# A change to a kernel

A Trainium2 kernel in raw Bass. Each change is traced through the code before it is run; then its result is given, and at the end why.

## The inputs

From the reference program:

~~~python
kernel_name = 'mk_lm_tower_d4_tok_ids1024_r4_240512'
~~~

The reference program's inputs, by name, type and shape:

~~~text
x: int32 [32, 128]
L0_tok_emb: float32 [768, 112]
L0_tok_proj_w: float32 [256, 112]
L0_attn_g_ln: float32 [256]
L0_attn_Wq: float32 [256, 256]
L0_attn_Wkv: float32 [256, 512]
L0_attn_Wo: float32 [256, 256]
L0_ffn_w_freq_real: float32 [256, 256]
L0_ffn_w_freq_imag: float32 [256, 256]
L0_ffn_bias: float32 [256]
L1_attn_in_proj_w: float32 [1024, 256]
L1_attn_conv_w: float32 [512, 64, 4]
L1_attn_conv_b: float32 [512]
L1_attn_ln_g: float32 [512]
L1_attn_ln_b: float32 [512]
L1_attn_fc_w: float32 [256, 512]
L1_attn_fc_b: float32 [256]
L1_attn_cproj_w: float32 [512, 256]
L1_attn_cproj_b: float32 [512]
L1_attn_out_w: float32 [256, 512]
L1_ffn_w_gate: float32 [768, 256]
L1_ffn_w_up: float32 [768, 256]
L1_ffn_w_down: float32 [256, 768]
L2_attn_Wq: float32 [256, 256]
L2_attn_Wk: float32 [256, 256]
L2_attn_Wv: float32 [256, 256]
L2_attn_Wo: float32 [256, 256]
L2_attn_W_gamma: float32 [16]
L2_attn_b_gamma: float32 [16]
L2_attn_W_lambda: float32 [16]
L2_attn_b_lambda: float32 [16]
L2_ffn_w_gate: float32 [704, 256]
L2_ffn_w_up: float32 [704, 256]
L2_ffn_w_down: float32 [256, 704]
L3_attn_in_proj_w: float32 [768, 256]
L3_attn_conv_w: float32 [512, 1, 4]
L3_attn_conv_b: float32 [512]
L3_attn_x_proj_w: float32 [128, 512]
L3_attn_dt_proj_w: float32 [512, 512]
L3_attn_dt_proj_b: float32 [512]
L3_attn_A_log: float32 [512, 64]
L3_attn_D: float32 [512]
L3_attn_out_proj_w: float32 [256, 512]
L3_ffn_router_w: float32 [256, 14]
L3_ffn_w1: float32 [14, 256, 512]
L3_ffn_b1: float32 [14, 512]
L3_ffn_w2: float32 [14, 512, 256]
L3_ffn_b2: float32 [14, 256]
~~~

## The kernel

This version passes the check below. Parts that the changes do not touch are left out, as marked.

~~~python
from contextlib import ExitStack
import numpy as np
import concourse.bass as bass
from concourse import mybir
F32 = mybir.dt.float32
BF16 = mybir.dt.bfloat16
I32 = mybir.dt.int32
I16 = mybir.dt.int16
U16 = mybir.dt.uint16
ALU = mybir.AluOpType
ACT = mybir.ActivationFunctionType
AX = mybir.AxisListType
RMAX = bass.bass_isa.ReduceOp.max
P = 128
SEQS = 32
D = 256
GT = 4
TOK = GT * P
NG = SEQS // GT
KD = D // P
HEADS, DH = 16, 16
BUCKETS, HASH = 768, 112
INNER = 512
CI = INNER // P
TAPS = 4
PAD = P + TAPS - 1
FFN1 = 768
FFN2 = 704
EXPERTS, FE = 14, 512
ETILES = SEQS + EXPERTS - 1
ROWS = ETILES * P
MASKED = -1.0e30
ROUND = 1.5 * 2.0 ** 23
CREDIT = 64
class Fillings:
    def __init__(self):
        self.base = [CREDIT] * 8
    def stage(self, names, loops):
        uses = [len(names[b::8]) for b in range(8)]
        st = Stage({n: i for i, n in enumerate(names)}, list(self.base), uses)
        self.base = [a + loops * u for a, u in zip(self.base, uses)]
        return st
class Stage:
    def __init__(self, index, base, uses):
        self.index, self.base, self.uses = index, base, uses
    def bank(self, name):
        return self.index[name] % 8
    def nth(self, name, g):
        i = self.index[name]
        return g * self.uses[i % 8] + (self.base[i % 8] + i // 8 + 1)
class Signal:
    def __init__(self, sem, per):
        self.sem, self.per = sem, per
    def at(self, g, n):
        return g * self.per + (2 * self.per + n)
def back_by(g, m, n, per):
    return (g, m - n + 1) if m >= n else (g - 1, m - n + per + 1)
class Chain:
    def __init__(self, eng, sem):
        self.eng, self.sem, self.n, self.local, self.turns, self.g, self.per = eng, sem, 0, 0, 1, None, 0
    def loop(self, g, per, turns):
        self.n += self.local
        self.g, self.per, self.turns, self.local = g, per, turns, 0
    def end(self):
        assert self.local == self.per, (self.local, self.per)
        self.n += self.turns * self.per
        self.g, self.local = None, 0
    def did(self, ins):
        ins.then_inc(self.sem, 1)
        self.local += 1
    def value(self):
        return self.n + self.local if self.g is None else self.g * self.per + (self.n + self.local)
    def wait(self):
        self.eng.wait_ge(self.sem, self.value())
def fill_names(*parts):
    out = []
    for p in parts:
        if isinstance(p, tuple):
            out += [f"{p[0]}{i}" for i in range(p[1])]
        else:
            out += p if isinstance(p, list) else [p]
    return out
def build(nc, T, out, last_stage=99):
    ctx = ExitStack()
    with ctx:
        def sb(name, shape, dt=F32):
            return ctx.enter_context(nc.sbuf_tensor(name, shape, dt))
        def sem(name):
            return ctx.enter_context(nc.semaphore(name))
        signals = []
        def signal(name, per):
            s = Signal(sem(name), per)
            signals.append(s)
            return s
        H = sb("residual", [P, SEQS, D])
# ... lines 96 to 102 left out
        PS = ctx.enter_context(nc.psum_tensor("ps", [P, 8, 512], F32))
        IDENT = consts[:, 0:P]
        INCL = consts[:, P:2 * P]
        AFTER = consts[:, 2 * P:3 * P]
        DECAY = consts[:, 3 * P:4 * P]
        MASK_QK = masks[:, 0, :]
        MASK_ST = masks[:, 1, :]
        def cut(region, *shapes):
            at, views = 0, []
            for shape in shapes:
                n = int(np.prod(shape))
                v = region[:, at:at + n]
                if len(shape) == 2:
                    v = v.rearrange("p (a b) -> p a b", a=shape[0])
                elif len(shape) == 3:
                    v = v.rearrange("p (a b c) -> p a b c", a=shape[0], b=shape[1])
                views.append(v)
                at += n
            assert at <= region.shape[1], (at, region.shape)
            return views
        XN, XT = cut(work, (GT, D), (KD, TOK))
# ... lines 124 to 139 left out
        fill = Fillings()
        ENGINES = 5
        def opened(pe, st, name, g):
            b = st.bank(name)
            pe.wait_ge(bank_free[b], st.nth(name, g) - 1)
            return PS[:, b, :]
        def filled(eng, st, name, g):
            b = st.bank(name)
            eng.wait_ge(bank_full[b], st.nth(name, g))
            return PS[:, b, :]
        def full(st, name):
            return bank_full[st.bank(name)]
        def free(st, name):
            return bank_free[st.bank(name)]
        def read_by_pe(eng, st, name, g):
            eng.wait_ge(bank_full[st.bank(name)], st.nth(name, g))
        carried = [0]
        def carry(act):
            carried[0] += 1
            act.activation(scratch[:, carried[0] % 32:carried[0] % 32 + 1], minus_half[:, 0:1], ACT.Copy)
        def end_stage(eng, n):
            eng.drain().then_inc(stage_done, 1)
            eng.wait_ge(stage_done, ENGINES * n)
        def stored(eng, st, name, g):
            eng.wait_ge(bank_free[st.bank(name)], st.nth(name, g))
        def ln_stats(v, group, n, mul=1.0, add=1e-5):
            v.wait_ge(xn_ready, n)
            v.wait_ge(rstd_ready, n)
            for j in range(GT):
                v.bn_stats(stats[:, j, :], H[:, group * GT + j, :]).then_inc(ln_chain, 1)
            v.wait_ge(ln_chain, n * 8 + 4)
            v.memset(small[:, 254:255], 0.0)
            for j in range(GT):
                v.bn_aggr(moments[:, j, :], stats[:, j, :]).then_inc(ln_chain, 1)
            v.wait_ge(ln_chain, n * 8 + 8)
            v.tensor_scalar(varb, moments[:, :, 1], mul, add, ALU.mult, ALU.add).then_inc(moments_ready, 1)
        def ln_apply(v, group, n, dst=None):
            v.wait_ge(rstd_ready, n + 1)
            for j in range(GT):
                ins = v.tensor_scalar(XN[:, j, :] if dst is None else dst[:, j, :], H[:, group * GT + j, :],
                                      moments[:, j, 0:1], rstd[:, j:j + 1], ALU.subtract, ALU.mult)
            ins.then_inc(xn_ready, 1)
        def ln_rstd(pool, n):
            pool.wait_ge(moments_ready, n + 1)
            pool.tensor_tensor(rstd, varb, minus_half, ALU.pow).then_inc(rstd_ready, 1)
        def keep_warm(pe, ps, n):
            for _ in range(n):
                pe.matmul(ps.rearrange("p (m k) -> p m k", m=4), identb[:, :],
                          identb[:, :].unsqueeze(1).to_broadcast([P, 4, P]), start=True, stop=True)
        def transpose_xn(pe, st, g, n, ready=None):
            pe.wait_ge(ready or xn_ready, n + 1)
            for k in range(KD):
                ps = opened(pe, st, f"xt{k}", g)
                for j in range(GT):
                    mm = pe.transpose(ps[:, j * P:(j + 1) * P], XN[:, j, k * P:(k + 1) * P], IDENT)
                mm.then_inc(full(st, f"xt{k}"), 1)
        def store_xt(act, st, g, last_use):
            read_by_pe(act, st, last_use, g - 1)
            for k in range(KD):
                act.activation(XT[:, k, :], filled(act, st, f"xt{k}", g), ACT.Copy) \
                   .then_inc(free(st, f"xt{k}"), 1)
        def residual(v, st, g, prefix):
            for j in range(2):
                ps = filled(v, st, f"{prefix}{j}", g)
                h = H[:, bass.ds(g * GT + 2 * j, 2), :]
                v.tensor_tensor(h, ps.rearrange("p (a b) -> p a b", a=2), h, ALU.add) \
                 .then_inc(free(st, f"{prefix}{j}"), 1)
        def matmuls(pe, out_ap, pairs):
            for i, (w, x) in enumerate(pairs):
                mm = pe.matmul(out_ap, w, x, start=(i == 0), stop=(i == len(pairs) - 1))
            return mm
        def channels(pe, st, prefix, g, W, X, n, width=P):
            for m in range(n):
                ps = opened(pe, st, f"{prefix}{m}", g)
                matmuls(pe, ps, [(W[:, k, m * P:(m + 1) * P], X[:, k, :]) for k in range(X.shape[1])]) \
                    .then_inc(full(st, f"{prefix}{m}"), 1)
        def tokens(pe, st, prefix, g, X, W):
            for m in range(2):
                ps = opened(pe, st, f"{prefix}{m}", g)
                for j in range(2):
                    t = 2 * m + j
                    mm = matmuls(pe, ps[:, j * D:(j + 1) * D],
                                 [(X[:, k, t * P:(t + 1) * P], W[:, k, :]) for k in range(X.shape[1])])
                mm.then_inc(full(st, f"{prefix}{m}"), 1)
        tok = fill.stage(fill_names("t", ("h", 2)), NG)
        TP, = cut(regionA, (D,))
        E4 = rest[:, 0:2 * 16 * HASH].rearrange("p (s k n) -> p s k n", s=2, k=16)
        E1 = rest[:, 4000:4000 + 4 * HASH].rearrange("p (a b) -> p a b", a=4)
        ET = rest[:, 5000:5000 + TOK]
        HX = rest[:, 6000:6000 + 12 * 32].bitcast(I32).rearrange("p (a b) -> p a b", a=12)
        IDS = rest[:, 6500:6500 + 96].bitcast(I32).rearrange("p (a b) -> p a b", a=3)
        KI = rest[:, 6600:6600 + 8 * 32].bitcast(I32).rearrange("p (a b) -> p a b", a=8)
        HASHES = small[:, 48:48 + 128].bitcast(I32).rearrange("p (a b) -> p a b", a=4)
        ids_loaded, ids_cleared = sem("ids_loaded"), sem("ids_cleared")
        hash_pool, hash_dve = sem("hash_pool"), sem("hash_dve")
        rows_gathered = [sem("rows_gathered0"), sem("rows_gathered1")]
        index_ready = sem("index_ready")
        INDEX = rest[:, 7000:7032].bitcast(I32).rearrange("p (s h j) -> p s h j", s=2, h=4)
        rows_summed = signal("rows_summed", 1)
        four = lambda f, b: [f"{f}{b}_{m}" for m in range(4)]
        a0 = fill.stage(fill_names(("xt", 2), ("q", 4), ("k", 4), ("v", 2), four("s", 0), four("s", 1),
                                   four("pt", 0), four("s", 2), "pv0", four("pt", 1), four("s", 3), "d0", "pv1",
                                   four("pt", 2), "d1", "pv2", four("pt", 3), "d2", "pv3", "d3", ("w", 2)), NG)
        WQ, WK, WO, WV = cut(regionB, (KD, 512), (KD, 512), (4, D), (KD, D))
        GLN = small[:, 200:202]
        QT, KB, V1, SD, PT, OS, RC, OT, TO_HEAD = cut(rest, (4, TOK), (4, 4 * TOK), (GT * HEADS, 32), (8, 4 * P),
                                                  (8, 4 * P), (2, 4 * P), (2, 4 * P), (4, TOK), (P,))
        KB = KB.rearrange("p m (r t) -> p m r t", r=4)
        MX = small[:, 176:192]
        weights_scaled = sem("weights_scaled")
        max_ready = signal("max_ready", 4)
        probs_ready = signal("probs_ready", 4)
        heads_ready = signal("heads_ready", 4)
        pads0 = sem("pads0")
        v_ones = sem("v_ones")
        f0p = fill.stage(fill_names(("a", 2), ("b", 2), ("m", 2)), 1)
        f0 = fill.stage(fill_names(("xt", 2), ("w", 2)), NG)
        COS, SIN, NSIN, WR, WI, AT, BT = cut(rest, (KD, D), (KD, D), (KD, D), (KD, D), (KD, D), (KD, D), (KD, D))
        FBIAS, = cut(regionA[:, 256:512], (D,))
        FM, = cut(regionA[:, 512:1024], (KD, D))
# ... lines 260 to 263 left out
        WIN, CONV, WFC, WCP, WOUT = cut(regionB, (KD, 2 * INNER), (CI, TAPS * P), (CI, D), (KD, INNER), (CI, D))
        HT, GATE, HG, Z, ZT, ROWB, ONES, MEANW = cut(rest, (CI, GT * PAD), (CI, TOK), (CI, TOK), (GT, D), (KD, TOK),
                                                     (D,), (P,), (D,))
        HT = HT.rearrange("p c (s t) -> p c s t", s=GT)
        LNB_ROWS = cut(rest[:, 2096:2096 + CI * P], (CI, P))[0]
        L1V = small[:, 200:220]
        FCB = cut(regionA[:, 1024:1280], (D,))[0]
# ... lines 271 to 284 left out
        RAW_U, RAW_G, RAW_D = cut(RAW1, (C1, D), (C1, D), (KD, FFN1))
        BLK_M, BLK_S, BLK_I = cut(rest[:, 4608:4608 + 3 * 144], (144,), (144,), (144,))
        UQ = rest[:, 0:12288].bitcast(I16).rearrange("p (g m t) -> p g m t", g=NG, m=C1)
        GQ = rest[:, 12288:24576].bitcast(I16).rearrange("p (g m t) -> p g m t", g=NG, m=C1)
        SG, SQ, TB = cut(rest[:, 24576:28952], (2, TOK), (2, TOK // 2), (2, TOK))
        SQ = rest[:, 24576 + 1024:24576 + 1536].bitcast(U16).rearrange("p (a t) -> p a t", a=2)
        OI = XN.rearrange("p a b -> p (a b)")[:, 0:512].bitcast(I16).rearrange("p (a t) -> p a t", a=2)
        OB1 = XT
        OQ = rest[:, 24576:24576 + C1 * TOK].rearrange("p (a b) -> p a b", a=C1)
# ... lines 294 to 297 left out
        PMAX, GMAX = stat1[:, 192:194], stat1[:, 194:196]
# ... lines 299 to 307 left out
        sig_used, products, quant_out = signal("sig_used", C1), signal("products", C1), signal("quant_out", C1)
        sigmoids3, t_ready, tq_ready, o_ready = (signal("sigmoids3", C1), signal("t_ready", C1),
                                                 signal("tq_ready", C1), signal("o_ready", C1))
        o_int, oi_ready, oq_ready = signal("o_int", C1), signal("oi_ready", C1), signal("oq_ready", C1)
        Q15 = 1.0 / 32767.0
        x_fills, a_fills = (lambda b: [f"x{b}_{m}" for m in range(4)]), (lambda b: [f"a{b}_{m}" for m in range(4)])
        l2 = fill.stage(fill_names(("xt", 2), ("k", 2), ("q", 4), ("v", 4), a_fills(0), "rt", x_fills(0),
                                   x_fills(1), a_fills(1), "y0", x_fills(2), a_fills(2), "y1",
                                   x_fills(3), a_fills(3), "y2", "y3", ("w", 2)), NG)
        WQ2, WV2, WO2, WK2 = cut(regionB, (KD, 512), (KD, 512), (4, D), (KD, D))
        QD, VT2, KS, KP, SQK, DD, PM, OT2, SMALL2, STARTS, ROWS_OF, RT, PARTS = cut(
            rest, (4, 4 * TOK), (4, TOK), (GT, D), (GT * HEADS, 32), (GT, D), (8, 4 * P), (8, 4 * P), (4, TOK),
            (1000,), (4 * P,), (HEADS * P // 2,), (GT * P // 2,), (GT * 3 * HEADS // 2,))
        QD = QD.rearrange("p m (r t) -> p m r t", r=4)
        ROWS_OF = ROWS_OF.bitcast(BF16).rearrange("p (h s) -> p h s", h=HEADS)
        RT = RT.bitcast(BF16).rearrange("p (b t) -> p b t", b=GT)
        PARTS = PARTS.bitcast(BF16).rearrange("p (b i h) -> p b i h", b=GT, i=3)
        NH = GT * HEADS
        SSQ, KSUM, RNORM, KBAR, ZZ, SIG2, RHO, REST2, KF, HALF64, VEC2, SAME_HEAD = cut(
            SMALL2, (NH,), (NH,), (NH,), (NH,), (2 * NH,), (2 * NH,), (NH,), (NH,), (NH,), (NH,), (4 * HEADS,),
            (HEADS,))
        spread_ready, pads2 = sem("spread_ready"), sem("pads2")
        l2_cleared = sem("l2_cleared")
        norm2_ready, rnorm_ready = signal("norm2_ready", 1), signal("rnorm_ready", 1)
# ... lines 332 to 338 left out
        HF = FFN2 // 2
        C2 = 6
        LAST = FFN2 - (C2 - 1) * P
# ... lines 342 to 349 left out
        HTT = rest[:, 2816:2816 + 2 * C2 * P].rearrange("p (a c t) -> p a c t", a=2, c=C2)
# ... lines 351 to 366 left out
        TU = 3
        me = fill.stage(fill_names(("ex", TU), ("eh", TU), ("et", TU), ("eo", TU)), ETILES // TU)
        W1E, W2E = rest[:, 14600:14600 + EXPERTS * KD * FE], rest[:, 0:EXPERTS * CI * D]
        NE = SEQS * EXPERTS
# ... lines 371 to 373 left out
        CMP = CMP.rearrange("p a b -> p (a b)").rearrange("p (t e) -> p t e", e=EXPERTS)
# ... lines 375 to 379 left out
        SUMS, WTOK = stat1[:, 96:128], stat1[:, 128:160]
        POS = INTS[:, 0:32].bitcast(I32)
        INDEX3 = INTS[:, 32:40].bitcast(I32).rearrange("p (s j) -> p s j", s=2)
        IONE = INTS[:, 40:44].bitcast(I32)
        NTI = INTS[:, 44:58].bitcast(I32)
        TEI = INTS[:, 60:60 + ETILES].bitcast(I32)
        POSF = INTS[:, 110:142]
        OHT = INTS[:, 150:150 + ETILES]
        YB = work[:, 0:2 * GT * D].rearrange("p (s j n) -> p s j n", s=2, j=GT)
        xs = nc.dram_tensor("expert_rows", [ROWS, D], F32, kind="Internal").ap()
        ys = nc.dram_tensor("expert_outputs", [ROWS, D], F32, kind="Internal").ap()
# ... lines 391 to 403 left out
        def load_padded(sp, q, k, n, cleared):
            sp.wait_ge(cleared, 1)
            for i in range(KD):
                for dst, name in (q, k):
                    sp.dma_start(dst[:, i, :].rearrange("p (h c) -> p h c", h=HEADS)[:, :, 0:DH],
                                 T[name][i * P:(i + 1) * P, :].rearrange("p (h c) -> p h c", h=HEADS)) \
                      .then_inc(w_loaded[n], 16)
        def load_rows_padded(sp, dst, name, n):
            rows = T[name].rearrange("(m r c) n -> r c m n", m=4, r=4)
            for r in range(4):
                sp.dma_start(dst[32 * r:32 * r + DH, :, :], rows[r]).then_inc(w_loaded[n], 16)
# ... lines 415 to 429 left out
        def _(sp):
# ... lines 431 to 482 left out
            for e in range(EXPERTS):
                sp.dma_start(W1E[:, e * KD * FE:(e + 1) * KD * FE].rearrange("p (k n) -> p k n", k=KD),
                             T["w1"][e].rearrange("(k p) n -> p k n", p=P)).then_inc(w_loaded[8], 16)
            sp.wait_ge(zeros_ready, 1)
            xz = xs.rearrange("(p r) n -> p (r n)", p=P)
# ... lines 488 to 501 left out
            with sp.Fori(0, ETILES // TU) as i:
                for u in range(TU):
                    read_by_pe(sp, me, f"ex{u}", i - 1)
                    sp.dma_start(PX[:, u, :], xs[bass.ds((i * TU + u) * P, P), :]).then_inc(x_loaded[u], 16)
            end_stage(sp, 10)
            with sp.Fori(0, NG) as g:
                sp.wait_ge(out_ready.sem, out_ready.at(g, 1))
                sp.dma_start(out[bass.ds(g * GT, GT), :, :].rearrange("b p d -> p b d"),
                             H[:, bass.ds(g * GT, GT), :]).then_inc(out_stored, 16)
            sp.wait_ge(out_stored, 16 * NG)
        @block.gpsimd
        def _(pool):
# ... lines 514 to 544 left out
                                E4[:, s, 4 * j + h, :], None, T["emb"],
                                bass.IndirectOffsetOnAxis(INDEX[:, s, h, j:j + 1], 0)).then_inc(rows_gathered[s], 16)
            end_stage(pool, 1)
            ln_rstd(pool, 0)
            for m in range(4):
                pool.memset(KB[:, m, :, :], 0.0).then_inc(pads0, 1)
            with pool.Fori(0, NG) as g:
                def normalise(b):
                    stored(pool, a0, f"d{b}", g)
                    stored(pool, a0, f"pv{b}", g)
                    read_by_pe(pool, a0, "w1", g - 1)
                    pool.tensor_tensor(OT[:, :, b * P:(b + 1) * P], OS[:, b % 2, :].rearrange("p (m t) -> p m t", m=4),
                                       RC[:, b % 2, :].rearrange("p (m t) -> p m t", m=4), ALU.mult) \
                        .then_inc(heads_ready.sem, 1)
                normalise(0)
                normalise(1)
                ln_rstd(pool, g + 1)
# ... lines 562 to 581 left out
            end_stage(pool, 5)
            pool.memset(HALF64, -0.5)
            ln_rstd(pool, 35)
            for m in range(4):
                pool.memset(QD[:, m, :, :], 0.0).then_inc(pads2, 1)
            pool.memset(KP, 0.0).then_inc(pads2, 1)
            with pool.Fori(0, NG) as g:
                pool.wait_ge(norm2_ready.sem, norm2_ready.at(g, 1))
                pool.tensor_tensor(RNORM, SSQ, HALF64, ALU.pow).then_inc(rnorm_ready.sem, 1)
                ln_rstd(pool, g + 36)
            end_stage(pool, 6)
            pool.memset(RAW2[:, 0:2 * C2 * D], 0.0).then_inc(raw2_cleared, 1)
            ln_rstd(pool, 44)
# ... lines 595 to 608 left out
            def scatter(g, s):
                pool.wait_ge(rows_ready, g + 1)
                pool.tensor_tensor(INDEX3[:, s, :], POS[:, bass.ds(g * GT, GT)], IONE, ALU.mult).then_inc(index_set, 1)
                pool.wait_ge(index_set, g + 2)
                pool.tensor_tensor(small[:, 255:256], minus_half[:, 0:1], minus_half[:, 0:1], ALU.mult)
                for j in range(GT):
                    pool.indirect_dma_start(xs, bass.IndirectOffsetOnAxis(INDEX3[:, s, j:j + 1], 0), XN[:, j, :],
                                            None).then_inc(rows_scattered, 16)
# ... lines 617 to 636 left out
        def _(act):
# ... lines 638 to 647 left out
            with act.Fori(0, NG) as g:
                store_xt(act, a0, g, "v1")
                read_by_pe(act, a0, "s3_3", g - 1)
                for m in range(4):
                    act.activation(QT[:, m, :], filled(act, a0, f"q{m}", g), ACT.Copy).then_inc(free(a0, f"q{m}"), 1)
                act.wait_ge(pads0, 4)
                for m in (2, 3):
                    ps = filled(act, a0, f"k{m}", g)
# ... lines 656 to 665 left out
                def exps(b):
                    for m in range(4):
                        stored(act, a0, f"s{b}_{m}", g)
                    sd = SD[:, 4 * (b % 2):4 * (b % 2) + 4, :]
                    act.activation(sd, sd, ACT.Exp, scale=DH ** -0.5).then_inc(probs_ready.sem, 1)
                def store_pt(b):
                    if b >= 2:
                        read_by_pe(act, a0, f"pv{b - 2}", g)
                    for m in range(4):
                        act.activation(PT[:, 4 * (b % 2) + m, :], filled(act, a0, f"pt{b}_{m}", g), ACT.Copy) \
                           .then_inc(free(a0, f"pt{b}_{m}"), 1)
                def store_pv(b):
                    act.wait_ge(heads_ready.sem, heads_ready.at(*back_by(g, b, 2, 4)))
                    act.activation(OS[:, b % 2, :], filled(act, a0, f"pv{b}", g), ACT.Copy) \
                       .then_inc(free(a0, f"pv{b}"), 1)
# ... lines 681 to 762 left out
            with act.Fori(0, NG) as g:
# ... lines 764 to 769 left out
                read_by_pe(act, l2, "a3_3", g - 1)
                act.wait_ge(pads2, 4)
                for m in range(4):
                    ps = filled(act, l2, f"q{m}", g)
# ... lines 774 to 779 left out
                        act.wait_ge(gates_in.sem, gates_in.at(g, 1))
                        act.activation(SIG2, ZZ, ACT.Sigmoid).then_inc(gates_out.sem, 1)
                    act.activation(VT2[:, m, :], filled(act, l2, f"v{m}", g), ACT.Copy).then_inc(free(l2, f"v{m}"), 1)
                read_by_pe(act, l2, "x3_3", g - 1)
                ps = filled(act, l2, "rt", g)[0:3 * HEADS, :].rearrange("p (b t) -> p b t", b=GT)
                act.activation(RT[0:3 * HEADS, :, 1:P], ps[:, :, 1:P], ACT.Copy).then_inc(free(l2, "rt"), 1)
                read_by_pe(act, l2, "w1", g - 1)
                for b in range(GT):
                    act.activation(OT2[:, :, b * P:(b + 1) * P],
                                   filled(act, l2, f"y{b}", g).rearrange("p (m t) -> p m t", m=4), ACT.Copy) \
                       .then_inc(free(l2, f"y{b}"), 1)
            end_stage(act, 6)
            for k in range(KD):
                for half in range(2):
                    n = 384 if half == 0 else FFN2 - 384
                    for i, W in enumerate((WU2, WG2)):
                        f = f"wt{4 * i + 2 * k + half}"
# ... lines 797 to 807 left out
                def silus(b):
                    act.wait_ge(silu_free.sem, silu_free.at(*back_by(g, b, 2, GT)))
                    for i, f in enumerate("ab"):
                        act.activation(SL2[:, b % 2, i * HF:(i + 1) * HF], filled(act, f2, f"g{f}{b}", g)[:, 0:HF],
                                       ACT.Silu).then_inc(free(f2, f"g{f}{b}"), 1)
                def store_h(b):
                    f = "w0" if b in (2, 3) else "w1"
                    read_by_pe(act, f2, f, g if b in (2, 3) else g - 1)
                    act.activation(HTT[:, b % 2, 0:4, :],
                                   filled(act, f2, f"ha{b}", g).rearrange("p (c t) -> p c t", c=4), ACT.Copy) \
                       .then_inc(free(f2, f"ha{b}"), 1)
                    ps = filled(act, f2, f"hb{b}", g)
                    act.activation(HTT[:, b % 2, 4, :], ps[:, 0:P], ACT.Copy)
                    act.activation(HTT[0:LAST, b % 2, 5, :], ps[0:LAST, P:2 * P], ACT.Copy) \
                       .then_inc(free(f2, f"hb{b}"), 1)
# ... lines 823 to 849 left out
            with act.Fori(0, ETILES // TU) as i:
# ... lines 851 to 858 left out
                for u in range(TU):
# ... lines 860 to 862 left out
                    stored(act, me, f"eo{u}", i)
                    act.dma_start(ys[bass.ds((i * TU + u) * P, P), :], PEY[:, u, :]).then_inc(y_stored[u], 16)
            end_stage(act, 10)
        @block.vector
        def _(v):
# ... lines 868 to 911 left out
            with v.Fori(0, NG) as g:
                v.wait_ge(pads0, 4)
                read_by_pe(v, a0, "s3_3", g - 1)
                for m in (0, 1):
                    ps = filled(v, a0, f"k{m}", g)
                    for r in range(4):
                        q = slice(32 * r, 32 * r + 32)
                        ins = v.tensor_copy(KB[q, m, r, :], ps[q, :])
                    ins.then_inc(free(a0, f"k{m}"), 1)
                def scores(b):
                    read_by_pe(v, a0, f"pt{b - 2 if b >= 2 else b + 2}_3", g if b >= 2 else g - 1)
                    for m in range(4):
                        ps = filled(v, a0, f"s{b}_{m}", g).rearrange("p (r k) -> p r k", r=4)
                        stored(v, a0, f"s{b - 1 if b else 3}_{m}", g if b else g - 1)
                        v.reduce_max(MX[:, 4 * m:4 * m + 4], ps, AX.X).then_inc(max_ready.sem, 1)
                        v.wait_ge(max_ready.sem, g * 16 + (8 + 4 * b + m + 1))
                        v.tensor_tensor(SD[:, 4 * (b % 2) + m, :].rearrange("p (r k) -> p r k", r=4), ps,
                                        MX[:, 4 * m:4 * m + 4].unsqueeze(2).to_broadcast([P, 4, P]), ALU.subtract) \
                         .then_inc(free(a0, f"s{b}_{m}"), 1)
                def divide(b):
                    v.wait_ge(heads_ready.sem, heads_ready.at(*back_by(g, b, 2, 4)))
                    v.reciprocal(RC[:, b % 2, :], filled(v, a0, f"d{b}", g)).then_inc(free(a0, f"d{b}"), 1)
                for b in range(GT):
                    scores(b)
                divide(0)
                divide(1)
                nxt = (g + 1) % NG
                ln_stats(v, nxt, g + 1, **twice)
                divide(2)
                ln_apply(v, nxt, g + 1)
                divide(3)
                residual(v, a0, g, "w")
            end_stage(v, 2)
            for m in range(2):
                v.tensor_copy(AT[:, m, :], filled(v, f0p, f"a{m}", 0)[:, 0:D]).then_inc(free(f0p, f"a{m}"), 1)
                v.tensor_copy(BT[:, m, :], filled(v, f0p, f"b{m}", 0)[:, 0:D]).then_inc(free(f0p, f"b{m}"), 1)
            v.wait_ge(w_loaded[2], 96)
            ln_stats(v, 0, 9)
# ... lines 950 to 1016 left out
            def block_scales(raw, n, width, m, s, inv, top):
                v.tensor_reduce(m, raw.rearrange("p (n w) -> p n w", w=width), AX.X, ALU.max,
                                apply_absolute_value=True).then_inc(ch.sem, 1)
                ch.local += 1
                ch.wait()
                ch.did(v.tensor_scalar(s, m, 1.0 / top, 1e-12, ALU.mult, ALU.max))
                ch.wait()
                ch.did(v.reciprocal(inv, s))
                ch.wait()
            def by_block(x, n, width):
                return x.unsqueeze(2).to_broadcast([P, n, width])
            def blocks(x, width):
                return x.rearrange("p (n w) -> p n w", w=width)
# ... lines 1030 to 1036 left out
            def whole(i, maxima, n):
                v.tensor_reduce(PMAX[:, 0:n], maxima, AX.X, ALU.max).then_inc(partition_max, 1)
                v.wait_ge(whole_max, i + 1)
            def step(ins):
                ch.did(ins)
                ch.wait()
# ... lines 1043 to 1058 left out
            def quantise_x(st, g):
                read_by_pe(v, st, "xt1", g - 1)
                for j in range(GT):
                    ins = v.tensor_scalar(XN[:, j, :], H[:, g * GT + j, :], MEANS[:, bass.ds(g * GT + j, 1)],
                                          RSX[:, bass.ds(g * GT + j, 1)], ALU.subtract, ALU.mult)
                ch.did(ins)
                ch.wait()
                v.tensor_scalar(XN, XN, ROUND, ROUND, ALU.add, ALU.subtract).then_inc(xq_ready, 1)
# ... lines 1067 to 1155 left out
            with v.Fori(0, NG) as g:
# ... lines 1157 to 1175 left out
                step(v.tensor_tensor(RHO, SIG2[:, 0:NH], SIG2[:, NH:2 * NH], ALU.mult))
                read_by_pe(v, l2, "rt", g - 1)
                rho, left = RHO.rearrange("p (a h) -> p a h", a=GT), REST2.rearrange("p (a h) -> p a h", a=GT)
                step(v.tensor_copy(PARTS[:, :, 0, :], rho))
# ... lines 1180 to 1182 left out
                step(v.scalar_tensor_tensor(out=KF, in0=RHO, scalar=1.0, in1=RNORM, op0=ALU.subtract, op1=ALU.mult))
                read_by_pe(v, l2, "y3", g - 1)
                v.wait_ge(pads2, 5)
                v.scalar_tensor_tensor(out=KP[:, :, 0:DH], in0=keys, scalar=-1.0,
                                       in1=KF.unsqueeze(2).to_broadcast([P, NH, DH]), op0=ALU.mult,
                                       op1=ALU.mult).then_inc(keys_ready.sem, 1)
                for b in range(GT):
                    stored(v, l2, f"a{b - 2 if b >= 2 else b + 2}_3", g if b >= 2 else g - 1)
                    read_by_pe(v, l2, f"y{b - 2 if b >= 2 else b + 2}", g if b >= 2 else g - 1)
                    for i in range(5):
                        if i < 4:
                            v.tensor_tensor_scan(DD[:, 4 * (b % 2) + i, :], filled(v, l2, f"x{b}_{i}", g), STARTS, 0.0,
                                                 ALU.mult, ALU.add).then_inc(free(l2, f"x{b}_{i}"), 1)
                        if i > 0:
                            m = i - 1
                            stored(v, l2, f"x{b}_{m}", g)
                            v.tensor_tensor(PM[:, 4 * (b % 2) + m, :], filled(v, l2, f"a{b}_{m}", g),
                                            DD[:, 4 * (b % 2) + m, :], ALU.mult).then_inc(free(l2, f"a{b}_{m}"), 1)
                nxt = (g + 1) % NG
                ln_stats(v, nxt, g + 36)
                ln_apply(v, nxt, g + 36)
                residual(v, l2, g, "w")
                ch.end()
            end_stage(v, 6)
            def fp4(x, m, t, s3, n, last):
                sc, inv = s3[:, 0:n], s3[:, n:2 * n]
                mi = m.bitcast(I32)
                block_scales(x, n, 16, s3[:, 2 * n:3 * n], sc, inv, 6.0)
                step(v.tensor_tensor(blocks(x, 16), blocks(x, 16), by_block(inv, n, 16), ALU.mult))
                step(v.tensor_scalar(mi, x.bitcast(I32), 0x7F800000, 0x00400000, ALU.bitwise_and, ALU.bitwise_or))
                step(v.tensor_scalar(m, m, 1.5, 2.0 ** 22, ALU.max, ALU.mult))
                step(v.scalar_tensor_tensor(out=t, in0=x, scalar=1.0 - 2.0 ** -24, in1=m, op0=ALU.mult, op1=ALU.add))
                step(v.tensor_tensor(t, t, m, ALU.subtract))
                return v.tensor_tensor(blocks(x, 16), blocks(t, 16), by_block(sc, n, 16), ALU.mult)
# ... lines 1217 to 1291 left out
            v.memset(ONESE, 1.0).then_inc(ones_ready, 1)
            def keep_moments(group):
                v.tensor_copy(MEANS[:, bass.ds(group * GT, GT)], moments[:, :, 0])
                return v.tensor_copy(RSTDS[:, bass.ds(group * GT, GT)], rstd)
# ... lines 1296 to 1300 left out
            def by_tile(x):
                return x.unsqueeze(2).to_broadcast([P, GT, EXPERTS])
# ... lines 1303 to 1354 left out
            def rows(g):
                for j in range(GT):
                    ins = v.tensor_scalar(XN[:, j, :], H[:, g * GT + j, :], MEANS[:, bass.ds(g * GT + j, 1)],
                                          RSTDS[:, bass.ds(g * GT + j, 1)], ALU.subtract, ALU.mult)
                ins.then_inc(rows_ready, 1)
# ... lines 1360 to 1382 left out
        def _(pe):
# ... lines 1384 to 1404 left out
            with pe.Fori(0, NG) as g:
                transpose_xn(pe, a0, g, g)
                for k in range(KD):
                    stored(pe, a0, f"xt{k}", g)
                channels(pe, a0, "q", g, WQ, XT, 4)
                channels(pe, a0, "k", g, WK, XT, 4)
                tokens(pe, a0, "v", g, XT, WV)
                def scores(b):
                    for m in range(4):
                        ps = opened(pe, a0, f"s{b}_{m}", g).rearrange("p (r k) -> p r k", r=4)
                        if b == 0:
                            stored(pe, a0, f"q{m}", g)
                            stored(pe, a0, f"k{m}", g)
                        pe.matmul(ps, identb[:, :], MASK_QK.unsqueeze(1).to_broadcast([P, 4, P]), start=True,
                                  stop=False)
                        pe.matmul(ps, QT[:, m, b * P:(b + 1) * P], KB[:, m, :, b * P:(b + 1) * P], start=False,
                                  stop=True).then_inc(full(a0, f"s{b}_{m}"), 1)
                def transpose_probs(b):
                    pe.wait_ge(probs_ready.sem, probs_ready.at(g, b + 1))
                    for m in range(4):
                        ps = opened(pe, a0, f"pt{b}_{m}", g)
                        for r in range(4):
                            mm = pe.transpose(ps[:, r * P:(r + 1) * P],
                                              SD[:, 4 * (b % 2) + m, r * P:(r + 1) * P], IDENT)
                        mm.then_inc(full(a0, f"pt{b}_{m}"), 1)
                def values(b):
                    ps = opened(pe, a0, f"pv{b}", g)
                    if b == 0:
                        stored(pe, a0, "v0", g)
                        stored(pe, a0, "v1", g)
                    for m in range(4):
                        stored(pe, a0, f"pt{b}_{m}", g)
                        for r in range(4):
                            mm = pe.matmul(ps[32 * r:32 * r + 32, m * P:(m + 1) * P], V1[:, b * HEADS + 4 * m + r, :],
                                           PT[:, 4 * (b % 2) + m, r * P:(r + 1) * P], start=True, stop=True,
                                           tile_position=(0, 32 * r))
                    mm.then_inc(full(a0, f"pv{b}"), 1)
                def row_sums(b):
                    ps = opened(pe, a0, f"d{b}", g)
                    stored(pe, a0, f"pv{b}", g)
                    pe.matmul(ps, TO_HEAD, OS[:, b % 2, :], start=True, stop=True).then_inc(full(a0, f"d{b}"), 1)
# ... lines 1446 to 1455 left out
                row_sums(1)
                values(2)
                transpose_probs(3)
                row_sums(2)
                values(3)
                row_sums(3)
                pe.wait_ge(heads_ready.sem, heads_ready.at(g, 4))
                tokens(pe, a0, "w", g, OT, WO)
            end_stage(pe, 2)
            pe.wait_ge(w_loaded[2], 96)
            for name, W1, X1, W2, X2 in (("a", WR, COS, WI, SIN), ("b", WI, COS, WR, NSIN)):
                for m in range(KD):
                    ps = opened(pe, f0p, f"{name}{m}", 0)
                    c = slice(m * P, (m + 1) * P)
# ... lines 1470 to 1563 left out
            with pe.Fori(0, NG) as g:
# ... lines 1565 to 1570 left out
                def queries(b):
                    for m in range(4):
                        ps = opened(pe, l2, f"a{b}_{m}", g)
                        if b == 0:
                            stored(pe, l2, f"q{m}", g)
                            stored(pe, l2, f"v{m}", g)
                        pe.matmul(ps.rearrange("p (r t) -> p r t", r=4), VT2[:, m, b * P:(b + 1) * P],
                                  QD[:, m, :, b * P:(b + 1) * P], start=True, stop=True) \
                          .then_inc(full(l2, f"a{b}_{m}"), 1)
                def decays(b):
                    stored(pe, l2, "rt", g)
                    for m in range(4):
                        ps = opened(pe, l2, f"x{b}_{m}", g)
                        for r in range(4):
                            mm = pe.matmul(ps[:, r * P:(r + 1) * P], ROWS_OF[0:3 * HEADS, 4 * m + r, :],
                                           RT[0:3 * HEADS, b, :], start=True, stop=True)
                        mm.then_inc(full(l2, f"x{b}_{m}"), 1)
                def outputs2(b):
                    pe.wait_ge(keys_ready.sem, keys_ready.at(g, 1))
                    ps = opened(pe, l2, f"y{b}", g)
                    for m in range(4):
                        stored(pe, l2, f"a{b}_{m}", g)
                        for r in range(4):
                            mm = pe.matmul(ps[32 * r:32 * r + 32, m * P:(m + 1) * P], KP[:, b * HEADS + 4 * m + r, :],
                                           PM[:, 4 * (b % 2) + m, r * P:(r + 1) * P], start=True, stop=True,
                                           tile_position=(0, 32 * r))
                    mm.then_inc(full(l2, f"y{b}"), 1)
                queries(0)
                ps = opened(pe, l2, "rt", g)
                keep_warm(pe, ps, 12)
                pe.wait_ge(parts_ready.sem, parts_ready.at(g, 1))
                for b in range(GT):
                    mm = pe.matmul(ps[0:3 * HEADS, b * P:(b + 1) * P], PARTS[:, b, :, :].rearrange("p i h -> p (i h)"),
                                   identb[:, :], start=True, stop=True)
                mm.then_inc(full(l2, "rt"), 1)
                decays(0)
                decays(1)
# ... lines 1608 to 1610 left out
                queries(2)
                outputs2(1)
                decays(3)
                queries(3)
                outputs2(2)
                outputs2(3)
                for b in range(GT):
                    stored(pe, l2, f"y{b}", g)
                tokens(pe, l2, "w", g, OT2, WO2)
            end_stage(pe, 6)
            pe.wait_ge(raw2_quantised, 1)
            for i, W in enumerate((RAW2_U, RAW2_G)):
                for k in range(KD):
                    for half in range(2):
                        f = f"wt{4 * i + 2 * k + half}"
# ... lines 1626 to 1647 left out
                def gate_up(b):
                    for name, W in (("g", WG2), ("u", WU2)):
                        for i, f in enumerate("ab"):
                            ps = opened(pe, f2, f"{name}{f}{b}", g)
                            matmuls(pe, ps[:, 0:HF], [(XT[:, k, b * P:(b + 1) * P], W[:, k, i * HF:(i + 1) * HF])
                                                      for k in range(KD)]).then_inc(full(f2, f"{name}{f}{b}"), 1)
                def transposes(b):
                    pe.wait_ge(h4_ready.sem, h4_ready.at(g, b + 1))
                    ps = opened(pe, f2, f"ha{b}", g)
                    for c in range(4):
                        mm = pe.transpose(ps[:, c * P:(c + 1) * P], HB2[:, b % 2, c * P:(c + 1) * P], IDENT)
                    mm.then_inc(full(f2, f"ha{b}"), 1)
                    ps = opened(pe, f2, f"hb{b}", g)
                    pe.transpose(ps[:, 0:P], HB2[:, b % 2, 4 * P:5 * P], IDENT)
                    pe.transpose(ps[0:LAST, P:2 * P], HB2[:, b % 2, 5 * P:FFN2], IDENT) \
                      .then_inc(full(f2, f"hb{b}"), 1)
                def down(i):
                    ps = opened(pe, f2, f"w{i}", g)
                    for b in (2 * i, 2 * i + 1):
                        stored(pe, f2, f"ha{b}", g)
                        stored(pe, f2, f"hb{b}", g)
                        mm = matmuls(pe, ps[:, (b % 2) * D:(b % 2 + 1) * D],
                                     [(HTT[0:(P if c < C2 - 1 else LAST), b % 2, c, :],
                                       WD2[0:(P if c < C2 - 1 else LAST), c, :]) for c in range(C2)])
                    mm.then_inc(full(f2, f"w{i}"), 1)
# ... lines 1673 to 1757 left out
def kernel(**inputs):
# ... lines 1759 to 1786 left out
    data.update({
        "l2_wq": a["L2_attn_Wq"].T, "l2_wk": a["L2_attn_Wk"].T, "l2_wv": a["L2_attn_Wv"].T, "l2_wo": a["L2_attn_Wo"].T,
        "same_head": np.tile(np.eye(HEADS, dtype=np.float32), (3, 1)),
# ... lines 1790 to 1802 left out
    for name, x in data.items():
        arrays[name] = np.ascontiguousarray(x)
        T[name] = nc.dram_tensor(name, arrays[name].shape, mybir.dt.from_np(arrays[name].dtype),
                                 kind="ExternalInput").ap()
    out = nc.dram_tensor("out", (SEQS, P, D), F32, kind="ExternalOutput").ap()
# ... lines 1808 to 1811 left out
~~~

## The check

Each version is built for the chip and then run in the instruction-level simulator with its race detector on. The run must end, and the outputs must be finite and agree with the reference within bounds. A version can fail by a data race, a semaphore race, a deadlock, NaN or inf, wrong values, a read of memory that it has not written, or a refusal by the build. The simulator fills memory that was never written with NaN and refuses most reads of bytes that still belong to an earlier tile. The race detector takes semaphore waits and drains, with what follows from them, as order. Queue order serves between TensorE's matmuls and transposes, except in the row-tile case below; on another engine it does not order a compute instruction's write after an earlier compute instruction's read, whatever the distance. It also counts as data races, when nothing orders them, two engines on one PSUM bank and 32-partition quadrant, reads included; two matmuls from different row tiles of one tiling mode into one bank and quadrant; and two Pool instructions in which different Q7 cores both read or both write the same 16 partitions, the cores being counted from each operand's start partition. A wait on an engine's compute instruction covers its earlier compute instructions. Most reads of SBUF or PSUM bytes last written under another tensor's name are refused, padding included.

## Change 1, to the kernel above

~~~diff
--- before.py
+++ after.py
@@ -198,10 +198,10 @@
             for k in range(KD):
                 act.activation(XT[:, k, :], filled(act, st, f"xt{k}", g), ACT.Copy) \
                    .then_inc(free(st, f"xt{k}"), 1)
-        def residual(v, st, g, prefix):
+        def residual(v, st, g, prefix, group=None):
             for j in range(2):
                 ps = filled(v, st, f"{prefix}{j}", g)
-                h = H[:, bass.ds(g * GT + 2 * j, 2), :]
+                h = H[:, bass.ds((g if group is None else group) * GT + 2 * j, 2), :]
                 v.tensor_tensor(h, ps.rearrange("p (a b) -> p a b", a=2), h, ALU.add) \
                  .then_inc(free(st, f"{prefix}{j}"), 1)
         def matmuls(pe, out_ap, pairs):
@@ -237,9 +237,10 @@
         INDEX = rest[:, 7000:7032].bitcast(I32).rearrange("p (s h j) -> p s h j", s=2, h=4)
         rows_summed = signal("rows_summed", 1)
         four = lambda f, b: [f"{f}{b}_{m}" for m in range(4)]
-        a0 = fill.stage(fill_names(("xt", 2), ("q", 4), ("k", 4), ("v", 2), four("s", 0), four("s", 1),
+        a0 = fill.stage(fill_names(("xt", 2), ("q", 4), ("k", 4), ("v", 2), ("w", 2), four("s", 0), four("s", 1),
                                    four("pt", 0), four("s", 2), "pv0", four("pt", 1), four("s", 3), "d0", "pv1",
-                                   four("pt", 2), "d1", "pv2", four("pt", 3), "d2", "pv3", "d3", ("w", 2)), NG)
+                                   four("pt", 2), "d1", "pv2", four("pt", 3), "d2", "pv3", "d3"), NG)
+        a0e = fill.stage(fill_names(("w", 2)), 1)
         WQ, WK, WO, WV = cut(regionB, (KD, 512), (KD, 512), (4, D), (KD, D))
         GLN = small[:, 200:202]
         QT, KB, V1, SD, PT, OS, RC, OT, TO_HEAD = cut(rest, (4, TOK), (4, 4 * TOK), (GT * HEADS, 32), (8, 4 * P),
@@ -311,9 +312,10 @@
         o_int, oi_ready, oq_ready = signal("o_int", C1), signal("oi_ready", C1), signal("oq_ready", C1)
         Q15 = 1.0 / 32767.0
         x_fills, a_fills = (lambda b: [f"x{b}_{m}" for m in range(4)]), (lambda b: [f"a{b}_{m}" for m in range(4)])
-        l2 = fill.stage(fill_names(("xt", 2), ("k", 2), ("q", 4), ("v", 4), a_fills(0), "rt", x_fills(0),
+        l2 = fill.stage(fill_names(("xt", 2), ("k", 2), ("q", 4), ("v", 4), ("w", 2), a_fills(0), "rt", x_fills(0),
                                    x_fills(1), a_fills(1), "y0", x_fills(2), a_fills(2), "y1",
-                                   x_fills(3), a_fills(3), "y2", "y3", ("w", 2)), NG)
+                                   x_fills(3), a_fills(3), "y2", "y3"), NG)
+        l2e = fill.stage(fill_names(("w", 2)), 1)
         WQ2, WV2, WO2, WK2 = cut(regionB, (KD, 512), (KD, 512), (4, D), (KD, D))
         QD, VT2, KS, KP, SQK, DD, PM, OT2, SMALL2, STARTS, ROWS_OF, RT, PARTS = cut(
             rest, (4, 4 * TOK), (4, TOK), (GT, D), (GT * HEADS, 32), (GT, D), (8, 4 * P), (8, 4 * P), (4, TOK),
@@ -548,11 +550,12 @@
             ln_rstd(pool, 0)
             for m in range(4):
                 pool.memset(KB[:, m, :, :], 0.0).then_inc(pads0, 1)
+            pool.memset(OT, 0.0).then_inc(pads0, 1)
             with pool.Fori(0, NG) as g:
                 def normalise(b):
                     stored(pool, a0, f"d{b}", g)
                     stored(pool, a0, f"pv{b}", g)
-                    read_by_pe(pool, a0, "w1", g - 1)
+                    read_by_pe(pool, a0, "w1", g)
                     pool.tensor_tensor(OT[:, :, b * P:(b + 1) * P], OS[:, b % 2, :].rearrange("p (m t) -> p m t", m=4),
                                        RC[:, b % 2, :].rearrange("p (m t) -> p m t", m=4), ALU.mult) \
                         .then_inc(heads_ready.sem, 1)
@@ -585,6 +588,7 @@
             for m in range(4):
                 pool.memset(QD[:, m, :, :], 0.0).then_inc(pads2, 1)
             pool.memset(KP, 0.0).then_inc(pads2, 1)
+            pool.memset(OT2, 0.0).then_inc(pads2, 1)
             with pool.Fori(0, NG) as g:
                 pool.wait_ge(norm2_ready.sem, norm2_ready.at(g, 1))
                 pool.tensor_tensor(RNORM, SSQ, HALF64, ALU.pow).then_inc(rnorm_ready.sem, 1)
@@ -783,7 +787,7 @@
                 read_by_pe(act, l2, "x3_3", g - 1)
                 ps = filled(act, l2, "rt", g)[0:3 * HEADS, :].rearrange("p (b t) -> p b t", b=GT)
                 act.activation(RT[0:3 * HEADS, :, 1:P], ps[:, :, 1:P], ACT.Copy).then_inc(free(l2, "rt"), 1)
-                read_by_pe(act, l2, "w1", g - 1)
+                read_by_pe(act, l2, "w1", g)
                 for b in range(GT):
                     act.activation(OT2[:, :, b * P:(b + 1) * P],
                                    filled(act, l2, f"y{b}", g).rearrange("p (m t) -> p m t", m=4), ACT.Copy) \
@@ -918,6 +922,7 @@
                         q = slice(32 * r, 32 * r + 32)
                         ins = v.tensor_copy(KB[q, m, r, :], ps[q, :])
                     ins.then_inc(free(a0, f"k{m}"), 1)
+                residual(v, a0, g, "w", (g + (NG - 1)) % NG)
                 def scores(b):
                     read_by_pe(v, a0, f"pt{b - 2 if b >= 2 else b + 2}_3", g if b >= 2 else g - 1)
                     for m in range(4):
@@ -940,7 +945,7 @@
                 divide(2)
                 ln_apply(v, nxt, g + 1)
                 divide(3)
-                residual(v, a0, g, "w")
+            residual(v, a0e, 0, "w", NG - 1)
             end_stage(v, 2)
             for m in range(2):
                 v.tensor_copy(AT[:, m, :], filled(v, f0p, f"a{m}", 0)[:, 0:D]).then_inc(free(f0p, f"a{m}"), 1)
@@ -1186,6 +1191,7 @@
                 v.scalar_tensor_tensor(out=KP[:, :, 0:DH], in0=keys, scalar=-1.0,
                                        in1=KF.unsqueeze(2).to_broadcast([P, NH, DH]), op0=ALU.mult,
                                        op1=ALU.mult).then_inc(keys_ready.sem, 1)
+                residual(v, l2, g, "w", (g + (NG - 1)) % NG)
                 for b in range(GT):
                     stored(v, l2, f"a{b - 2 if b >= 2 else b + 2}_3", g if b >= 2 else g - 1)
                     read_by_pe(v, l2, f"y{b - 2 if b >= 2 else b + 2}", g if b >= 2 else g - 1)
@@ -1201,8 +1207,8 @@
                 nxt = (g + 1) % NG
                 ln_stats(v, nxt, g + 36)
                 ln_apply(v, nxt, g + 36)
-                residual(v, l2, g, "w")
                 ch.end()
+            residual(v, l2e, 0, "w", NG - 1)
             end_stage(v, 6)
             def fp4(x, m, t, s3, n, last):
                 sc, inv = s3[:, 0:n], s3[:, n:2 * n]
@@ -1409,6 +1415,9 @@
                 channels(pe, a0, "q", g, WQ, XT, 4)
                 channels(pe, a0, "k", g, WK, XT, 4)
                 tokens(pe, a0, "v", g, XT, WV)
+                pe.wait_ge(pads0, 5)
+                pe.wait_ge(heads_ready.sem, heads_ready.at(g - 1, 4))
+                tokens(pe, a0, "w", g, OT, WO)
                 def scores(b):
                     for m in range(4):
                         ps = opened(pe, a0, f"s{b}_{m}", g).rearrange("p (r k) -> p r k", r=4)
@@ -1459,8 +1468,8 @@
                 row_sums(2)
                 values(3)
                 row_sums(3)
-                pe.wait_ge(heads_ready.sem, heads_ready.at(g, 4))
-                tokens(pe, a0, "w", g, OT, WO)
+            pe.wait_ge(heads_ready.sem, heads_ready.at(NG - 1, 4))
+            tokens(pe, a0e, "w", 0, OT, WO)
             end_stage(pe, 2)
             pe.wait_ge(w_loaded[2], 96)
             for name, W1, X1, W2, X2 in (("a", WR, COS, WI, SIN), ("b", WI, COS, WR, NSIN)):
@@ -1595,9 +1604,12 @@
                                            PM[:, 4 * (b % 2) + m, r * P:(r + 1) * P], start=True, stop=True,
                                            tile_position=(0, 32 * r))
                     mm.then_inc(full(l2, f"y{b}"), 1)
+                pe.wait_ge(pads2, 6)
+                for b in range(GT):
+                    stored(pe, l2, f"y{b}", g - 1)
+                tokens(pe, l2, "w", g, OT2, WO2)
                 queries(0)
                 ps = opened(pe, l2, "rt", g)
-                keep_warm(pe, ps, 12)
                 pe.wait_ge(parts_ready.sem, parts_ready.at(g, 1))
                 for b in range(GT):
                     mm = pe.matmul(ps[0:3 * HEADS, b * P:(b + 1) * P], PARTS[:, b, :, :].rearrange("p i h -> p (i h)"),
@@ -1614,9 +1626,9 @@
                 queries(3)
                 outputs2(2)
                 outputs2(3)
-                for b in range(GT):
-                    stored(pe, l2, f"y{b}", g)
-                tokens(pe, l2, "w", g, OT2, WO2)
+            for b in range(GT):
+                stored(pe, l2, f"y{b}", NG - 1)
+            tokens(pe, l2e, "w", 0, OT2, WO2)
             end_stage(pe, 6)
             pe.wait_ge(raw2_quantised, 1)
             for i, W in enumerate((RAW2_U, RAW2_G)):
~~~

### Trace

1. Hunks in order.
- `residual` gains `group`, which changes only the H index.
- `a0`: `("w", 2)` moves behind `("v", 2)`. New `a0e` holds two fills and one loop.
- `l2`: the same move, and new `l2e`.
- Pool, a0: OT memset as a fifth `pads0` increment. `normalise` waits for `w1` of trip g.
- Pool, l2: OT2 memset as a sixth `pads2` increment.
- ScalarE, l2: the OT2 copies wait for `w1` of trip g.
- VectorE, a0: residual goes after the k0/k1 copies, group (g+7)%8. After the loop there is an `a0e` residual on group 7.
- VectorE, l2: the same, placed after KP and before the scans.
- PE, a0: waits `pads0` 5 and heads_ready (g-1, 4), then the `w` fills. The tail fills `a0e`.
- PE, l2: waits `pads2` 6 and y0..y3 stored at g-1, then `w`. `keep_warm` goes. The tail fills `l2e`.

2. a0 fill numbering. xt 0-1, q 2-5, k 6-9, v 10-11, w 12-13 (banks 4, 5), s0 14-17, s1 18-21, pt0 22-25, s2 26-29, pv0 30, pt1 31-34, s3 35-38, d0 39, pv1 40, pt2 41-44, d1 45, pv2 46, pt3 47-50, d2 51, pv3 52, d3 53. The total is 54 as before: banks 0-5 have 7 uses, banks 6-7 have 6. Does the PE program open them in that order? It runs xt, q, k, v, w, scores, and ends with row_sums(1), values(2), transpose_probs(3), row_sums(2), values(3), row_sums(3), which matches the list tail. The middle (1446-1455) is left out, but the diff does not touch it and the relative order of those names is unchanged.

3. Could the new bank partners close a cycle in a0? w0 and w1 need q2 and q3 freed by ScalarE. s0 needs k0..k3 freed: k0, k1 by VectorE before its residual, k2, k3 by ScalarE. s1_0 and s1_1 need v0, v1. s1_2 and s1_3 need w0, w1, freed by the residual, which VectorE runs before `scores(0)` and which needs only the w fills, already issued by PE. From index 22 on, each fill and the one 8 earlier keep their old relation. At the next trip xt0 needs pt3_1, q2 needs pv3, q3 needs d3, k0 needs pv2. All are freed inside the earlier trip without any fill of the new one. No cycle.

4. heads_ready values. per = 4, so `at(g,n)` = 4g+8+n. Trip 0: at(-1,4) = 8, the starting credit that the `back_by` waits at g-1 also use (at(-1,3) = 7, at(-1,4) = 8). Trip 1: 12, after normalise(3) of trip 0. Trip 4: 24. Tail: at(7,4) = 40 = 8+32, reached exactly. Does pool block before reaching it? normalise(0) of trip g waits for `w1` of trip g. That fill waits for normalise(3) of trip g-1, which is earlier on the same queue. It closes.

5. OT between PE and pool. Trip 0: PE reads OT after `pads0` 5, which is the OT memset, the last of pool's five increments. normalise(0) writes OT only after w1 is full, hence after PE's reads, and also after the memset through PE's wait. Trip 3: PE reads trip 2's OT after 4*2+8+4 = 20, then pool overwrites on w1 of trip 3. Tail: nothing visible writes OT before `end_stage`. The memset covers all 4*512 columns and 128 partitions, so trip 0 reads no NaN. Pool memset into SBUF is legal. The existing waits of 4 on `pads0` still mean the four KB memsets, since one engine increments in order.

6. H in a0. Trip 0 adds OT(0)·WO = 0 to group 7; trip 1 updates group 0; trip 7 group 6; the tail group 7. Each group gets one real addition. Does ln_stats see a wrong value? Trip g reads group (g+1)%8: trip 6 reads group 7 before its real update and after adding zero, which is the right input. Trip 7 reads group 0, already updated in trip 1, as before.
The write of group g-1 follows ln_apply's read in trip g-2 on the same VectorE. Queue order is not enough there, but ln_apply increments xn_ready, PE waits for it in `transpose_xn`, and the residual waits for a later PE fill. bn_stats reads are covered by the ln_chain wait. The trip 0 write of group 7 and its later reads have many PE and bank waits between them through `free`.

7. The dynamic index is (g+7)%8*4 + 2j, largest 30 with width 2, inside 32. The `nxt` expression has the same form. In the tails g = 0 and group = 7 are plain integers, giving 28 and 30.

8. a0e. `fill.stage` runs after a0 and before f0p, as in time, so its base is a0's end value. Its fills use banks 0 and 1, whose previous fills are pt3_1 (48) and pt3_2 (49) of trip 7, freed by ScalarE. VectorE frees both before end_stage 2, and f0p continues from that base. Uses 1 and loops 1 agree with two fills.

9. l2 numbering. xt 0-1, k 2-3, q 4-7, v 8-11, w 12-13, a0 14-17, rt 18, x0 19-22, x1 23-26, a1 27-30, y0 31, x2 32-35, a2 36-39, y1 40, x3 41-44, a3 45-48, y2 49, y3 50. Total 51, unchanged. w needs q0, q1 freed (ScalarE). x0_1 and x0_2 (20, 21) need w0, w1, freed by the residual before the scans. Does VectorE reach it without x fills? Its printed earlier waits are rt and y3 of g-1 and pads2 5; PE waits on `parts_ready` only after `queries(0)`, and w precedes both. The next trip's xt1 and k0 need y2, y3, which ScalarE stores waiting only for w1 of its own trip. No cycle on the printed lines; 1157-1175 are left out but untouched.

10. OT2. Trip 0: stored(y, -1) lies at or below base and passes; `pads2` 6 covers the memset, and ScalarE's first write waits for w1 of trip 0. Trip g: PE waits for all four y stores of g-1. ScalarE then overwrites after w1 of trip g. The tail waits for y at trip 7. `v.wait_ge(pads2, 5)` still means KP, because the OT2 memset comes sixth. It closes.

11. Removed `keep_warm`. Are bytes of rt now unwritten? Four matmuls write [0:48] over all 512 columns with start=True, and ScalarE reads [0:48, :, 1:P]. The Trainium skill's PSUM page has a `first_mm` matmul overwrite its own elements, so the older filling is unimportant; clearing other columns' bits harms nothing, since no accumulation is open.

12. Has WO arrived by trip 0's earlier w, and do loads of later weights wait long enough? SP's lines 431-482 and PE's pre-loop waits are left out. A load keyed on `a0` `w1` of trip 7 would now come early, and a wait for WO just before the old w position is not in the printed removal. The visible pattern puts `end_stage` between stages, after the tail fills. The other engines' setup in `rest` at the two memsets is unseen as well. `ch.end()` counts are unaffected, because the residual does not use `ch.did`.

13. Weighing. The riskiest new access is PE's trip 0 read of OT before any head exists. It closes with `pe.wait_ge(pads0, 5)`, and the overwrite closes with `read_by_pe(pool, a0, "w1", g)`. Bank order, values, group indices and tails agree. What remains is the unseen weight loads. The forecast is a pass.

Verdict before the run: it passes the check (chance of passing: 87 in 100).

### Result

The version passed the check.

## Why change 1 passed

A near version deadlocked:

~~~text
DeadlockException: Deadlock detected!
simulate(): machine quiescent with 24 timeline(s) still parked — deadlock:
  core 0 I-1539: parked on SemWait { wait: SyncWait { sync_type: semaphore, id: 107, ant_name: Some("bank_full7"), wait_mode: sem_ge_reg, wait_value: None, wait_reg: Some("Activation_tmp_1536") }, receive_overhead_ns: 8 }
  core 0 I-177: parked on SemWait { wait: SyncWait { sync_type: semaphore, id: 119, ant_name: Some("stage_done"), wait_mode: sem_ge_imm, wait_value: Some(30), wait_reg: None }, receive_overhead_ns: 0 }
[cut]
~~~

From that version to this one:

~~~diff
--- before.py
+++ after.py
@@ -313,5 +313,5 @@
         Q15 = 1.0 / 32767.0
         x_fills, a_fills = (lambda b: [f"x{b}_{m}" for m in range(4)]), (lambda b: [f"a{b}_{m}" for m in range(4)])
-        l2 = fill.stage(fill_names(("xt", 2), ("k", 2), ("q", 4), ("v", 4), a_fills(0), ("w", 2), "rt", x_fills(0),
+        l2 = fill.stage(fill_names(("xt", 2), ("k", 2), ("q", 4), ("v", 4), ("w", 2), a_fills(0), "rt", x_fills(0),
                                    x_fills(1), a_fills(1), "y0", x_fills(2), a_fills(2), "y1",
                                    x_fills(3), a_fills(3), "y2", "y3"), NG)
@@ -1605,9 +1605,9 @@
                                            tile_position=(0, 32 * r))
                     mm.then_inc(full(l2, f"y{b}"), 1)
-                queries(0)
                 pe.wait_ge(pads2, 6)
                 for b in range(GT):
                     stored(pe, l2, f"y{b}", g - 1)
                 tokens(pe, l2, "w", g, OT2, WO2)
+                queries(0)
                 ps = opened(pe, l2, "rt", g)
                 pe.wait_ge(parts_ready.sem, parts_ready.at(g, 1))
~~~

The l2 order could most easily have broken between `a_fills(0)` and `x_fills(0)`. VectorE's loop runs the scan of `x{b}_{i}` first and then frees `a{b}_{i-1}`, so a0_0 is freed only after x0_1 has been filled.

In the passing list, w is 12-13, a0 14-17, rt 18 and x0 19-22. a0_0 shares bank 6 with x0_3 (22), which VectorE does not need until a0_0 and a0_1 are free. x1_0 needs a0_1, x1_1 needs a0_2 and x1_2 needs a0_3, all freed in time. The distance from a0_0 to x0_0 stays 5, as in the kernel before.

The near version puts w between them: a0 12-15, w 16-17, x0 still 19-22. x0_1 (20) then reuses bank 4 from a0_0 (12). PE's `opened` waits for a0_0 to be freed while VectorE waits for x0_1 to be full: a cycle in the first trip.

The message fits. In that numbering y0 is 31, bank 7, so the Activation wait on `bank_full7` is likely the OT2 copy's wait for y0. The `stage_done` wait of 30 is 5 × 6, an engine already at the end of stage 6. The printed part does not name the PE and VectorE pair. The rule comes from the code's bank numbering.

On a chip. No chip run of this version is shown, and a pass in the simulator leaves that open.

The trace in hindsight. The forecast was right. Steps 3 and 9, the bank partners, decided it, with steps 4 and 5 closing OT. Step 9 is incomplete: it tested w against x0_1 and x0_2 but never a0_0 against x0, the relation on which the near version deadlocks; recounted, a0_0 (14) meets x0_3 (22), which is safe. Step 12 rested on left-out lines for the weight loads, and step 9 took 1157-1175 as untouched; the pass settles both for the simulator.

To carry over. When a fill moves within a list that is dealt to eight banks, recompute for every fill near the move which one lies eight earlier, and check that the reader frees that one before it waits for the new fill.
